# A change to a kernel

A Trainium2 kernel in Tile for eight cores. Each change is traced through the code before it is run; then its result is given, and at the end why.

## The inputs

From the reference program:

~~~python
kernel_name = 'mk_flamingo_gated_d1_seqx_r4_d4dccf'
~~~

The reference program's inputs, by name, type and shape, before any split over the cores:

~~~text
x: bfloat16 [4, 512, 512]
ctx_2048: bfloat16 [4, 1601, 512]
g_xattn: bfloat16 [1]
g_ffn: bfloat16 [1]
L0_ffn_w_gate: bfloat16 [512, 2048]
L0_ffn_w_up: bfloat16 [512, 2048]
L0_ffn_w_down: bfloat16 [2048, 512]
~~~

## The kernel

This version passes the check below.

~~~python
from contextlib import ExitStack
import numpy as np
import ml_dtypes
from concourse import bass, mybir
BF = mybir.dt.bfloat16
F32 = mybir.dt.float32
I32 = mybir.dt.int32
U16 = mybir.dt.uint16
ALU = mybir.AluOpType
ACT = mybir.ActivationFunctionType
ENG = mybir.EngineType
PSUM = bass.MemoryType.PSUM
SCALE = 1.0 / float(np.sqrt(32.0))
NKC = 13
MAGIC = 0x5F3759DF
def input_shard_spec():
    return {
        "x": (("core_a", "core_b"), None, None),
        "ctx_2048": (("core_a", "core_b"), None, None),
    }
def mask_table():
    p = np.arange(128)[:, None]
    pos = np.arange(128)
    loc = (3 - pos // 32) * 32 + pos % 32
    tabs = []
    for par in range(2):
        vis = lambda t: (p <= 2 * t[None, :] + par + 1).astype(np.float32)
        m = [np.tile(vis((loc + 32)[96:]), (1, 4)), np.tile(vis((loc - 32)[:96]), (1, 4)), np.tile(vis((loc - 96)[:32]), (1, 4))]
        tabs.append(np.concatenate(m, 1))
    return np.stack(tabs).astype(ml_dtypes.bfloat16)
def kernel(tc, ins, outs):
    nc = tc.nc
    x, ctx = ins["x"], ins["ctx_2048"]
    wg, wu, wd = ins["L0_ffn_w_gate"], ins["L0_ffn_w_up"], ins["L0_ffn_w_down"]
    out = outs[0]
    pid = nc.partition_id()
    par = nc.snap(pid % 2)
    table = nc.inline_tensor(mask_table(), name="masks")
    eye = nc.inline_tensor(np.eye(128, dtype=np.float32).astype(ml_dtypes.bfloat16), name="eye")
    with ExitStack() as es:
        one = es.enter_context(tc.tile_pool(name="one", bufs=1))
        ppool = es.enter_context(tc.tile_pool(name="pp", bufs=2))
        work = es.enter_context(tc.tile_pool(name="work", bufs=2))
        ps2 = es.enter_context(tc.tile_pool(name="ps2", bufs=2, space=PSUM))
        ps1 = es.enter_context(tc.tile_pool(name="ps1", bufs=1, space=PSUM))
        es.enter_context(tc.manual_schedule(engines={ENG.PE, ENG.Activation, ENG.SP}))
        xin = one.tile([128, 2, 2, 512], BF, name="xin")
        xv = x.rearrange("o (b a r two) d -> a r (o b) two d", b=2, a=4, two=2)
        C = one.tile([128, NKC, 512], BF, name="C")
        cv = ctx.rearrange("o s d -> (o s) d")
        ident = one.tile([128, 128], BF, name="ident")
        def load_x(eng, b, a):
            eng.dma_start(out=xin[32 * a:32 * a + 32, b], in_=xv[3 - a][:, b])
        def load_c(eng, a, b):
            eng.dma_start(out=C[:, a:b, :], in_=cv[a * 128:b * 128, :].rearrange("(k p) d -> p k d", p=128))
        load_x(nc.sync, 0, 0)
        load_x(nc.scalar, 0, 1)
        load_x(nc.sync, 0, 2)
        load_x(nc.scalar, 0, 3)
        load_c(nc.sync, 0, 2)
        nc.scalar.dma_start(out=ident[:], in_=eye[:])
        load_c(nc.sync, 2, 4)
        load_c(nc.scalar, 4, 6)
        cst = one.tile([128, 640], BF, name="cst")
        warm = one.tile([128, 2], F32, name="warm")
        nc.vector.memset(warm[:], 0.0)
        warm2 = one.tile([128, 2], F32, name="warm2")
        nc.scalar.activation(warm2[:], warm[:], ACT.Tanh)
        load_c(nc.sync, 6, 8)
        load_c(nc.sync, 8, 10)
        load_c(nc.sync, 10, 12)
        nc.gpsimd.memset(C[64:128, 12, :], 0.0)
        nc.sync.dma_start(out=C[:65, 12, :], in_=cv[1536:1601, :])
        for a in range(4):
            load_x(nc.sync, 1, a)
        nc.gpsimd.dma_start(out=cst[:], in_=table[:][bass.ds(par, 1)].rearrange("o p f -> (o p) f"))
        gx = one.tile([128, 2], BF, name="gx")
        nc.gpsimd.dma_start(out=gx[:, 0:1], in_=ins["g_xattn"][:].partition_broadcast(128))
        nc.gpsimd.dma_start(out=gx[:, 1:2], in_=ins["g_ffn"][:].partition_broadcast(128))
        Wg = one.tile([128, 4, 2048], BF, name="Wg")
        Wu = one.tile([128, 4, 2048], BF, name="Wu")
        Wd = one.tile([128, 4, 4, 512], BF, name="Wd")
        wgv = wg.rearrange("(k p) i -> p k i", p=128)
        wuv = wu.rearrange("(k p) i -> p k i", p=128)
        wdv = wd.rearrange("(s p c) d -> p s c d", p=128, c=4)
        for s in range(2):
            nc.sync.dma_start(out=Wg[:, 2 * s:2 * s + 2, :], in_=wgv[:, 2 * s:2 * s + 2, :])
            nc.sync.dma_start(out=Wu[:, 2 * s:2 * s + 2, :], in_=wuv[:, 2 * s:2 * s + 2, :])
        for s in range(2):
            nc.sync.dma_start(out=Wd[:, 2 * s:2 * s + 2], in_=wdv[:, 2 * s:2 * s + 2])
        V1 = one.tile([128, NKC, 16, 33], BF, name="V1")
        KT = one.tile([128, 4, NKC * 128], BF, name="KT")
        QT = one.tile([128, 4, 2, 4, 128], BF, name="QT")
        nc.vector.memset(QT[:, :, 0], 0.0)
        nc.gpsimd.memset(QT[:, :, 1], 0.0)
        nc.gpsimd.memset(V1[:, 0:12, :, 32:33], 1.0)
        nc.gpsimd.memset(V1[:, 12, :, 32:33], 0.0)
        nc.gpsimd.memset(V1[0:65, 12, :, 32:33], 1.0)
        P12 = [one.tile([128, 4, 128], BF, name=f"P12_{i}") for i in range(2)]
        for t in P12:
            nc.gpsimd.memset(t[:], 0.0)
        mh = one.tile([128, 1], F32, name="mh")
        nc.gpsimd.memset(mh[:], -0.5)
        tg = one.tile([128, 2], F32, name="tg")
        def v1_copy(k0, k1):
            nc.gpsimd.tensor_copy(V1[:, k0:k1, :, 0:32], C[:, k0:k1, :].rearrange("p k (h d) -> p k h d", d=32))
        def rsqrt_newton(v, name):
            ve = work.tile([128, 1], F32, name=name + "e")
            nc.vector.tensor_scalar(out=ve[:], in0=v, scalar1=1e-5, scalar2=None, op0=ALU.add)
            h = work.tile([128, 1], I32, name=name + "h")
            nc.vector.tensor_scalar(out=h[:], in0=ve[:].bitcast(I32), scalar1=1, scalar2=None, op0=ALU.logical_shift_right)
            y = work.tile([128, 1], F32, name=name + "y")
            nc.vector.tensor_scalar(out=y[:].bitcast(I32), in0=h[:], scalar1=-1.0, scalar2=float(MAGIC), op0=ALU.mult, op1=ALU.add)
            c = 1.0
            for i in range(3):
                u = work.tile([128, 1], F32, name=f"{name}u{i}")
                nc.vector.scalar_tensor_tensor(out=u[:], in0=y[:], scalar=ve[:, 0:1], in1=y[:], op0=ALU.mult, op1=ALU.mult)
                z = work.tile([128, 1], F32, name=f"{name}z{i}")
                nc.vector.scalar_tensor_tensor(out=z[:], in0=u[:], scalar=3.0 * c * c, in1=y[:], op0=ALU.subtract, op1=ALU.mult)
                y = z
                c = -2.0 * c ** 3
            r = work.tile([128, 1], F32, name=name + "r")
            nc.vector.tensor_scalar(out=r[:], in0=y[:], scalar1=1.0 / c, scalar2=None, op0=ALU.mult)
            return r
        def rsqrt_pow(v, name):
            ve = work.tile([128, 1], F32, name=name + "e")
            nc.vector.tensor_scalar(out=ve[:], in0=v, scalar1=1e-5, scalar2=None, op0=ALU.add)
            r = work.tile([128, 1], F32, name=name + "r")
            nc.gpsimd.tensor_tensor(out=r[:], in0=ve[:], in1=mh[:], op=ALU.pow)
            return r
        def ln1(b):
            st = work.tile([128, 6], F32, name="st")
            mv = work.tile([128, 2], F32, name="mv")
            nc.vector.bn_stats(st[:], xin[:, b, bass.ds(par, 1), :].rearrange("p o d -> p (o d)"))
            nc.vector.bn_aggr(mv[:], st[:])
            r = rsqrt_newton(mv[:, 1:2], f"ln1{b}")
            xn = work.tile([128, 512], BF, name="xn")
            nc.vector.tensor_scalar(out=xn[:], in0=xin[:, b, bass.ds(par, 1), :].rearrange("p o d -> p (o d)"), scalar1=mv[:, 0:1], scalar2=r[:, 0:1],
                                    op0=ALU.subtract, op1=ALU.mult)
            return xn
        def q_transposes(xn):
            tp = ps2.tile([128, 4, 128], BF, name="tp", tag="AV")
            for k in range(4):
                nc.tensor.transpose(tp[:, k, :], xn[:, k * 128:(k + 1) * 128], ident[:])
            return tp
        def k_transposes(i):
            n = min(2, NKC - 2 * i)
            T = ps1.tile([128, 2, 4, 128], BF, name="T", tag="GU"[i % 2])
            for kk in range(n):
                for hc in range(4):
                    nc.tensor.transpose(T[:, kk, hc, :], C[:, 2 * i + kk, hc * 128:(hc + 1) * 128], ident[:])
            return T
        def k_evac(i, T, lo, hi, eng):
            n = min(2, NKC - 2 * i)
            src = T[:, 0:n, lo:hi].rearrange("p k c f -> p c k f")
            dst = KT[:, lo:hi, 2 * i * 128:(2 * i + n) * 128].rearrange("p c (k f) -> p c k f", k=n)
            if eng is nc.scalar:
                nc.scalar.copy(dst, src)
            else:
                eng.tensor_copy(dst, src)
        x1 = [one.tile([128, 512], F32, name=f"x1_{b}") for b in range(2)]
        st2 = [one.tile([128, 4, 6], F32, name=f"st2_{b}") for b in range(2)]
        rc = one.tile([128, 2, 16, 1], F32, name="rc")
        steps = [(b, hc, g) for b in range(2) for hc in range(4) for g in range((10 + 2 * b) // 2)]
        Ptile, AVtile = {}, {}
        def step_scores(t):
            b, hc, g = steps[t]
            last = 8 + 2 * b
            if g == 0:
                Ptile[b, hc] = ppool.tile([128, 12, 512], BF, name="P")
            P = Ptile[b, hc]
            S = ps2.tile([128, 2, 512], F32, name="S", tag="S")
            for h in range(2):
                k = 2 * g + h
                if k <= last:
                    nc.tensor.matmul(S[:, h, :], KT[:, hc, k * 128:(k + 1) * 128], QT[:, hc, b].rearrange("p j q -> p (j q)"),
                                     start=True, stop=True)
                else:
                    nc.tensor.matmul(S[:, h, 0:384], KT[:, hc, k * 128:(k + 1) * 128], QT[:, hc, b, :, 0:96],
                                     start=True, stop=True, skip_group_check=True)
                    nc.tensor.matmul(S[:, h, 384:512], KT[:, hc, (k + 1) * 128:(k + 2) * 128], QT[:, hc, b, :, 0:32],
                                     start=True, stop=True, skip_group_check=True)
            nc.scalar.activation(P[:, 2 * g:2 * g + 2, :], S[:], ACT.Exp, scale=SCALE)
            if 2 * g == last:
                pa = P[:, last].rearrange("p (h q) -> p h q", h=4)[:, :, 96:128]
                nc.vector.tensor_tensor(out=pa, in0=pa, in1=cst[:, 0:128].rearrange("p (h q) -> p h q", h=4), op=ALU.mult)
                pb = P[:, last + 1, 0:384]
                nc.vector.tensor_tensor(out=pb, in0=pb, in1=cst[:, 128:512], op=ALU.mult)
                z = P12[hc % 2]
                nc.vector.tensor_tensor(out=z[:, :, 0:32], in0=P[:, last + 1, 384:512].rearrange("p (h q) -> p h q", h=4),
                                        in1=cst[:, 512:640].rearrange("p (h q) -> p h q", h=4), op=ALU.mult)
        def step_values(t):
            b, hc, g = steps[t]
            last = 8 + 2 * b
            if g == 0:
                AVtile[b, hc] = ps2.tile([128, 4, 33], F32, name="AV")
            AV, P, z = AVtile[b, hc], Ptile[b, hc], P12[hc % 2]
            for k in (2 * g, 2 * g + 1) if 2 * g < last else (last, last + 1, last + 2):
                for hh in range(4):
                    n = 128
                    if k <= last:
                        lhs = P[:, k, hh * 128:(hh + 1) * 128]
                    elif k == last + 1:
                        lhs, n = P[:, k, hh * 96:(hh + 1) * 96], 96
                    else:
                        lhs = z[:, hh, :]
                    nc.tensor.matmul(AV[0:n, hh, :], lhs, V1[:, k, hc * 4 + hh, :], start=(k == 0 and hh == 0),
                                     stop=(k == last + 2), skip_group_check=True)
            if 2 * g == last:
                r = rc[:, b, hc * 4:hc * 4 + 4]
                nc.vector.reciprocal(r, AV[:, :, 32:33])
                o1 = work.tile([128, 4, 32], F32, name="o1")
                nc.vector.tensor_tensor(out=o1[:], in0=AV[:, :, 0:32], in1=r.to_broadcast([128, 4, 32]), op=ALU.mult)
                sl = slice(hc * 128, (hc + 1) * 128)
                nc.vector.scalar_tensor_tensor(out=x1[b][:, sl], in0=o1[:].rearrange("p h d -> p (h d)"), scalar=tg[:, 0:1],
                                               in1=xin[:, b, bass.ds(par, 1), sl].rearrange("p o d -> p (o d)"), op0=ALU.mult, op1=ALU.add)
                nc.vector.bn_stats(st2[b][:, hc, :], x1[b][:, sl])
        hT, hs = {}, {}
        def ffn_in(b):
            m2 = work.tile([128, 2], F32, name="m2")
            nc.vector.bn_aggr(m2[:], st2[b][:])
            r2 = rsqrt_pow(m2[:, 1:2], "ln2")
            h2 = work.tile([128, 512], BF, name="h2")
            nc.vector.tensor_scalar(out=h2[:], in0=x1[b][:], scalar1=m2[:, 0:1], scalar2=r2[:, 0:1],
                                    op0=ALU.subtract, op1=ALU.mult)
            return h2
        def ffn_transpose(b, h2):
            tp = ps1.tile([128, 4, 128], BF, name="tp2", tag="G")
            for k in range(4):
                nc.tensor.transpose(tp[:, k, :], h2[:, k * 128:(k + 1) * 128], ident[:])
            hT[b] = work.tile([128, 4, 128], BF, name="hT")
            nc.vector.tensor_copy(hT[b][:], tp[:])
            hs[b] = work.tile([128, 4, 4, 128], BF, name="hs")
        def gate_up(b, s, wide):
            if wide:
                GU = ps2.tile([128, 2, 4, 128], F32, name="GU", tag="S")
                G, U = GU[:, 0], GU[:, 1]
            else:
                G = ps1.tile([128, 4, 128], F32, name="G", tag="G")[:]
                U = ps1.tile([128, 4, 128], F32, name="U", tag="U")[:]
            for ps, W in ((G, Wg), (U, Wu)):
                for c in range(4):
                    for k in range(4):
                        nc.tensor.matmul(ps[:, c, :], W[:, k, 512 * s + c:512 * s + 512:4], hT[b][:, k, :],
                                         start=(k == 0), stop=(k == 3), skip_group_check=True)
                    yield
            h = work.tile([128, 4, 128], BF, name="h")
            a = work.tile([128, 4, 128], BF, name="a")
            if b == 0:
                th = work.tile([128, 4, 128], BF, name="th")
                nc.scalar.activation(th[:], G, ACT.Tanh, scale=0.5)
                a1 = work.tile([128, 4, 128], F32, name="a1")
                nc.vector.scalar_tensor_tensor(out=a1[:], in0=th[:], scalar=1.0, in1=G, op0=ALU.add, op1=ALU.mult)
                nc.vector.tensor_tensor(out=h[:], in0=a1[:], in1=U, op=ALU.mult)
                nc.vector.tensor_scalar(out=a[:].bitcast(U16), in0=h[:].bitcast(U16), scalar1=0x7FFF, scalar2=None, op0=ALU.bitwise_and)
            else:
                a1 = work.tile([128, 4, 128], F32, name="a1")
                nc.scalar.activation(a1[:], G, ACT.Silu)
                nc.vector.tensor_tensor(out=h[:], in0=a1[:], in1=U, op=ALU.mult)
                nc.scalar.activation(a[:], h[:], ACT.Abs)
            M = work.tile([128, 2, 128], BF, name="M")
            m = work.tile([128, 2, 128], BF, name="m")
            nc.vector.tensor_tensor(out=M[:], in0=a[:, 0:2, :], in1=a[:, 2:4, :], op=ALU.max)
            nc.vector.tensor_tensor(out=m[:], in0=a[:, 0:2, :], in1=a[:, 2:4, :], op=ALU.min)
            t1 = work.tile([128, 2, 128], BF, name="t1")
            nc.vector.tensor_tensor(out=t1[:, 0, :], in0=M[:, 0, :], in1=M[:, 1, :], op=ALU.min)
            nc.vector.tensor_tensor(out=t1[:, 1, :], in0=m[:, 0, :], in1=m[:, 1, :], op=ALU.max)
            th2 = work.tile([128, 1, 128], BF, name="th2")
            nc.vector.tensor_tensor(out=th2[:, 0, :], in0=t1[:, 0, :], in1=t1[:, 1, :], op=ALU.max)
            ge = work.tile([128, 4, 128], BF, name="ge")
            nc.vector.tensor_tensor(out=ge[:], in0=a[:], in1=th2[:].to_broadcast([128, 4, 128]), op=ALU.is_ge)
            nc.vector.tensor_tensor(out=hs[b][:, s], in0=ge[:], in1=h[:], op=ALU.mult)
            yield
        def down(b, Y, s, lo, hi):
            for c in range(4):
                nc.tensor.matmul(Y[:, lo:hi], hs[b][:, s, c, :], Wd[:, s, c, lo:hi], start=(s == 0 and c == 0), stop=(s == 3 and c == 3))
        def send(res, n, name):
            every = one.tile([128, 8, n], BF, name="every" + name)
            with tc.collective(replica_groups=[list(range(8))], shared_outs=[every[:]], sems=1) as cc:
                inc = cc.remote_dma_broadcast_einops(every[:], res, remote_sem=cc.sems[0], repeat="R p f -> S p R f")
                cc.wait_inc(cc.sems[0], inc, acquire=[every[:]])
            return every
        def store(b, every, lo, hi):
            ov = out.rearrange("b (g a r two) d -> g a r b two d", g=2, a=4, two=2)
            for a in range(4):
                src = every[32 * a:32 * a + 32, :, 0:hi - lo].rearrange("p (b t) d -> p b t d", t=2)
                if hi - lo == 512:
                    nc.sync.dma_start(out=ov[b, 3 - a].rearrange("r b t d -> r b (t d)"), in_=src.rearrange("p b t d -> p b (t d)"))
                else:
                    for t, eng in enumerate((nc.sync, nc.scalar)):
                        eng.dma_start(out=ov[b, 3 - a][:, :, t, lo:hi], in_=src[:, :, t, :])
        xn0 = ln1(0)
        T = k_transposes(0)
        k_evac(0, T, 0, 1, nc.scalar)
        tp = q_transposes(xn0)
        for j in range(4):
            r = slice(32 * j, 32 * j + 32)
            if j % 2:
                nc.scalar.copy(QT[r, 0, 0, j, :], tp[r, 0])
            else:
                nc.vector.tensor_copy(QT[r, 0, 0, j, :], tp[r, 0])
        T1 = k_transposes(1)
        step_scores(0)
        k_evac(1, T1, 0, 4, nc.vector)
        k_evac(0, T, 1, 4, nc.vector)
        for j in range(4):
            r = slice(32 * j, 32 * j + 32)
            nc.vector.tensor_copy(QT[r, 1:4, 0, j, :], tp[r, 1:4])
        T2 = k_transposes(2)
        step_scores(1)
        k_evac(2, T2, 0, 4, nc.vector)
        for i in range(3):
            v1_copy(2 * i, 2 * i + 2)
        nc.scalar.activation(tg[:], gx[:], ACT.Tanh)
        nc.vector.tensor_scalar(out=tg[:, 1:2], in0=tg[:, 1:2], scalar1=0.5, scalar2=None, op0=ALU.mult)
        n = len(steps)
        late = None
        filler = iter(())
        h2 = {}
        every = {}
        for t in range(n):
            if t + 3 <= 6:
                Tn = k_transposes(t + 3)
                k_evac(t + 3, Tn, 0, 4, nc.vector)
                v1_copy(2 * t + 6, min(2 * t + 8, NKC))
            if t + 2 < n:
                step_scores(t + 2)
            if late is not None:
                step_values(late)
                late = None
            b, hc, g = steps[t]
            if 2 * g == 8 + 2 * b:
                late = t
            else:
                step_values(t)
            if t == 5:
                xn1 = ln1(1)
                warmp = work.tile([128, 1], F32, name="warmp")
                nc.gpsimd.tensor_tensor(out=warmp[:], in0=mh[:], in1=mh[:], op=ALU.mult)
                nc.gpsimd.tensor_tensor(out=warmp[:], in0=warmp[:], in1=mh[:], op=ALU.pow)
            if t == 7:
                tp = q_transposes(xn1)
                for j in range(4):
                    r = slice(32 * j, 32 * j + 32)
                    nc.vector.tensor_copy(QT[r, :, 1, j, :], tp[r])
            if t == 20:
                h2[0] = ffn_in(0)
            if t == 23:
                ffn_transpose(0, h2[0])
                def fill0():
                    for s in range(4):
                        yield from gate_up(0, s, False)
                filler = fill0()
            if t >= 25:
                next(filler, None)
                next(filler, None)
        step_values(late)
        for _ in filler:
            pass
        h2[1] = ffn_in(1)
        Y0 = ps2.tile([128, 512], F32, name="Y0", tag="AV")
        for s in range(3):
            down(0, Y0, s, 0, 512)
        ffn_transpose(1, h2[1])
        down(0, Y0, 3, 0, 512)
        res0 = one.tile([128, 512], BF, name="res0")
        nc.vector.scalar_tensor_tensor(out=res0[:], in0=Y0[:], scalar=tg[:, 1:2], in1=x1[0][:], op0=ALU.mult, op1=ALU.add)
        ev0 = send(res0[:], 512, "0")
        store(0, ev0, 0, 512)
        nc.vector.tensor_scalar(out=tg[:, 1:2], in0=tg[:, 1:2], scalar1=2.0, scalar2=None, op0=ALU.mult)
        for s in range(4):
            for _ in gate_up(1, s, True):
                pass
            if s == 3:
                Y1 = ps2.tile([128, 512], F32, name="Y1", tag="AV")
                for q in range(4):
                    down(1, Y1, q, 0, 256)
                for q in range(4):
                    down(1, Y1, q, 256, 512)
        res1 = one.tile([128, 2, 256], BF, name="res1")
        for i in range(2):
            sl = slice(256 * i, 256 * i + 256)
            nc.vector.scalar_tensor_tensor(out=res1[:, i], in0=Y1[:, sl], scalar=tg[:, 1:2], in1=x1[1][:, sl], op0=ALU.mult, op1=ALU.add)
            ev = send(res1[:, i], 256, f"1{i}")
            store(1, ev, 256 * i, 256 * i + 256)
~~~

## The check

Each version is built for the chip and then run in the instruction-level simulator with its race detector on. The run must end, and the outputs must be finite and agree with the reference within bounds. A version can fail by a data race, a semaphore race, a deadlock, NaN or inf, wrong values, a read of memory that it has not written, or a refusal by the build. The simulator fills memory that was never written with NaN and refuses most reads of bytes that still belong to an earlier tile. Tile gives a tile its slot at its first write; tiles of one tag take their slots in the order in which the code first writes them, while other ready work may be reordered; a deadlock over slots is found when the kernel is built.

## Change 1, to the kernel above

~~~diff
--- before.py
+++ after.py
@@ -4,7 +4,6 @@
 from concourse import bass, mybir
 BF = mybir.dt.bfloat16
 F32 = mybir.dt.float32
-I32 = mybir.dt.int32
 U16 = mybir.dt.uint16
 ALU = mybir.AluOpType
 ACT = mybir.ActivationFunctionType
@@ -12,7 +11,6 @@
 PSUM = bass.MemoryType.PSUM
 SCALE = 1.0 / float(np.sqrt(32.0))
 NKC = 13
-MAGIC = 0x5F3759DF
 def input_shard_spec():
     return {
         "x": (("core_a", "core_b"), None, None),
@@ -43,7 +41,7 @@
         work = es.enter_context(tc.tile_pool(name="work", bufs=2))
         ps2 = es.enter_context(tc.tile_pool(name="ps2", bufs=2, space=PSUM))
         ps1 = es.enter_context(tc.tile_pool(name="ps1", bufs=1, space=PSUM))
-        es.enter_context(tc.manual_schedule(engines={ENG.PE, ENG.Activation, ENG.SP}))
+        es.enter_context(tc.manual_schedule(engines={ENG.PE, ENG.Activation, ENG.DVE, ENG.SP}))
         xin = one.tile([128, 2, 2, 512], BF, name="xin")
         xv = x.rearrange("o (b a r two) d -> a r (o b) two d", b=2, a=4, two=2)
         C = one.tile([128, NKC, 512], BF, name="C")
@@ -62,10 +60,12 @@
         load_c(nc.sync, 2, 4)
         load_c(nc.scalar, 4, 6)
         cst = one.tile([128, 640], BF, name="cst")
-        warm = one.tile([128, 2], F32, name="warm")
-        nc.vector.memset(warm[:], 0.0)
+        mh = one.tile([128, 1], F32, name="mh")
+        nc.gpsimd.memset(mh[:], -0.5)
+        zero = one.tile([128, 512], BF, name="zero")
+        nc.vector.memset(zero[:], 0.0)
         warm2 = one.tile([128, 2], F32, name="warm2")
-        nc.scalar.activation(warm2[:], warm[:], ACT.Tanh)
+        nc.scalar.activation(warm2[:], zero[:, 0:2], ACT.Tanh)
         load_c(nc.sync, 6, 8)
         load_c(nc.sync, 8, 10)
         load_c(nc.sync, 10, 12)
@@ -99,30 +99,10 @@
         P12 = [one.tile([128, 4, 128], BF, name=f"P12_{i}") for i in range(2)]
         for t in P12:
             nc.gpsimd.memset(t[:], 0.0)
-        mh = one.tile([128, 1], F32, name="mh")
-        nc.gpsimd.memset(mh[:], -0.5)
         tg = one.tile([128, 2], F32, name="tg")
         def v1_copy(k0, k1):
             nc.gpsimd.tensor_copy(V1[:, k0:k1, :, 0:32], C[:, k0:k1, :].rearrange("p k (h d) -> p k h d", d=32))
-        def rsqrt_newton(v, name):
-            ve = work.tile([128, 1], F32, name=name + "e")
-            nc.vector.tensor_scalar(out=ve[:], in0=v, scalar1=1e-5, scalar2=None, op0=ALU.add)
-            h = work.tile([128, 1], I32, name=name + "h")
-            nc.vector.tensor_scalar(out=h[:], in0=ve[:].bitcast(I32), scalar1=1, scalar2=None, op0=ALU.logical_shift_right)
-            y = work.tile([128, 1], F32, name=name + "y")
-            nc.vector.tensor_scalar(out=y[:].bitcast(I32), in0=h[:], scalar1=-1.0, scalar2=float(MAGIC), op0=ALU.mult, op1=ALU.add)
-            c = 1.0
-            for i in range(3):
-                u = work.tile([128, 1], F32, name=f"{name}u{i}")
-                nc.vector.scalar_tensor_tensor(out=u[:], in0=y[:], scalar=ve[:, 0:1], in1=y[:], op0=ALU.mult, op1=ALU.mult)
-                z = work.tile([128, 1], F32, name=f"{name}z{i}")
-                nc.vector.scalar_tensor_tensor(out=z[:], in0=u[:], scalar=3.0 * c * c, in1=y[:], op0=ALU.subtract, op1=ALU.mult)
-                y = z
-                c = -2.0 * c ** 3
-            r = work.tile([128, 1], F32, name=name + "r")
-            nc.vector.tensor_scalar(out=r[:], in0=y[:], scalar1=1.0 / c, scalar2=None, op0=ALU.mult)
-            return r
-        def rsqrt_pow(v, name):
+        def rsqrt(v, name):
             ve = work.tile([128, 1], F32, name=name + "e")
             nc.vector.tensor_scalar(out=ve[:], in0=v, scalar1=1e-5, scalar2=None, op0=ALU.add)
             r = work.tile([128, 1], F32, name=name + "r")
@@ -133,7 +113,7 @@
             mv = work.tile([128, 2], F32, name="mv")
             nc.vector.bn_stats(st[:], xin[:, b, bass.ds(par, 1), :].rearrange("p o d -> p (o d)"))
             nc.vector.bn_aggr(mv[:], st[:])
-            r = rsqrt_newton(mv[:, 1:2], f"ln1{b}")
+            r = rsqrt(mv[:, 1:2], f"ln1{b}")
             xn = work.tile([128, 512], BF, name="xn")
             nc.vector.tensor_scalar(out=xn[:], in0=xin[:, b, bass.ds(par, 1), :].rearrange("p o d -> p (o d)"), scalar1=mv[:, 0:1], scalar2=r[:, 0:1],
                                     op0=ALU.subtract, op1=ALU.mult)
@@ -219,7 +199,7 @@
         def ffn_in(b):
             m2 = work.tile([128, 2], F32, name="m2")
             nc.vector.bn_aggr(m2[:], st2[b][:])
-            r2 = rsqrt_pow(m2[:, 1:2], "ln2")
+            r2 = rsqrt(m2[:, 1:2], "ln2")
             h2 = work.tile([128, 512], BF, name="h2")
             nc.vector.tensor_scalar(out=h2[:], in0=x1[b][:], scalar1=m2[:, 0:1], scalar2=r2[:, 0:1],
                                     op0=ALU.subtract, op1=ALU.mult)
@@ -231,46 +211,57 @@
             hT[b] = work.tile([128, 4, 128], BF, name="hT")
             nc.vector.tensor_copy(hT[b][:], tp[:])
             hs[b] = work.tile([128, 4, 4, 128], BF, name="hs")
-        def gate_up(b, s, wide):
+        def gate_up(b, s, wide, post):
             if wide:
                 GU = ps2.tile([128, 2, 4, 128], F32, name="GU", tag="S")
                 G, U = GU[:, 0], GU[:, 1]
             else:
                 G = ps1.tile([128, 4, 128], F32, name="G", tag="G")[:]
                 U = ps1.tile([128, 4, 128], F32, name="U", tag="U")[:]
+            h = work.tile([128, 4, 128], BF, name="h")
+            a = work.tile([128, 4, 128], BF, name="a")
+            a1 = work.tile([128, 4, 128], F32, name="a1")
+            th = work.tile([128, 4, 128], BF, name="th")
+            M = work.tile([128, 2, 128], BF, name="M")
+            m = work.tile([128, 2, 128], BF, name="m")
+            t1 = work.tile([128, 2, 128], BF, name="t1")
+            th2 = work.tile([128, 1, 128], BF, name="th2")
+            ge = work.tile([128, 4, 128], BF, name="ge")
+            silu = b == 1
+            def p0():
+                if silu:
+                    nc.scalar.activation(a1[:], G, ACT.Silu)
+                else:
+                    nc.scalar.activation(th[:], G, ACT.Tanh, scale=0.5)
+            def p1():
+                if not silu:
+                    nc.vector.scalar_tensor_tensor(out=a1[:], in0=th[:], scalar=1.0, in1=G, op0=ALU.add, op1=ALU.mult)
+            def p2():
+                nc.vector.tensor_tensor(out=h[:], in0=a1[:], in1=U, op=ALU.mult)
+                if silu:
+                    nc.scalar.activation(a[:], h[:], ACT.Abs)
+                else:
+                    nc.vector.tensor_scalar(out=a[:].bitcast(U16), in0=h[:].bitcast(U16), scalar1=0x7FFF, scalar2=None, op0=ALU.bitwise_and)
+            def p3():
+                nc.vector.tensor_tensor(out=M[:], in0=a[:, 0:2, :], in1=a[:, 2:4, :], op=ALU.max)
+                nc.vector.tensor_tensor(out=m[:], in0=a[:, 0:2, :], in1=a[:, 2:4, :], op=ALU.min)
+                nc.vector.tensor_tensor(out=t1[:, 0, :], in0=M[:, 0, :], in1=M[:, 1, :], op=ALU.min)
+                nc.vector.tensor_tensor(out=t1[:, 1, :], in0=m[:, 0, :], in1=m[:, 1, :], op=ALU.max)
+                nc.vector.tensor_tensor(out=th2[:, 0, :], in0=t1[:, 0, :], in1=t1[:, 1, :], op=ALU.max)
+            def p4():
+                nc.vector.tensor_tensor(out=ge[:], in0=a[:], in1=th2[:].to_broadcast([128, 4, 128]), op=ALU.is_ge)
+                nc.vector.tensor_tensor(out=hs[b][:, s], in0=ge[:], in1=h[:], op=ALU.mult)
             for ps, W in ((G, Wg), (U, Wu)):
                 for c in range(4):
                     for k in range(4):
                         nc.tensor.matmul(ps[:, c, :], W[:, k, 512 * s + c:512 * s + 512:4], hT[b][:, k, :],
                                          start=(k == 0), stop=(k == 3), skip_group_check=True)
+                    if c == 3:
+                        if W is Wg:
+                            post("g", p0, p1)
+                        else:
+                            post("u", p2, p3, p4)
                     yield
-            h = work.tile([128, 4, 128], BF, name="h")
-            a = work.tile([128, 4, 128], BF, name="a")
-            if b == 0:
-                th = work.tile([128, 4, 128], BF, name="th")
-                nc.scalar.activation(th[:], G, ACT.Tanh, scale=0.5)
-                a1 = work.tile([128, 4, 128], F32, name="a1")
-                nc.vector.scalar_tensor_tensor(out=a1[:], in0=th[:], scalar=1.0, in1=G, op0=ALU.add, op1=ALU.mult)
-                nc.vector.tensor_tensor(out=h[:], in0=a1[:], in1=U, op=ALU.mult)
-                nc.vector.tensor_scalar(out=a[:].bitcast(U16), in0=h[:].bitcast(U16), scalar1=0x7FFF, scalar2=None, op0=ALU.bitwise_and)
-            else:
-                a1 = work.tile([128, 4, 128], F32, name="a1")
-                nc.scalar.activation(a1[:], G, ACT.Silu)
-                nc.vector.tensor_tensor(out=h[:], in0=a1[:], in1=U, op=ALU.mult)
-                nc.scalar.activation(a[:], h[:], ACT.Abs)
-            M = work.tile([128, 2, 128], BF, name="M")
-            m = work.tile([128, 2, 128], BF, name="m")
-            nc.vector.tensor_tensor(out=M[:], in0=a[:, 0:2, :], in1=a[:, 2:4, :], op=ALU.max)
-            nc.vector.tensor_tensor(out=m[:], in0=a[:, 0:2, :], in1=a[:, 2:4, :], op=ALU.min)
-            t1 = work.tile([128, 2, 128], BF, name="t1")
-            nc.vector.tensor_tensor(out=t1[:, 0, :], in0=M[:, 0, :], in1=M[:, 1, :], op=ALU.min)
-            nc.vector.tensor_tensor(out=t1[:, 1, :], in0=m[:, 0, :], in1=m[:, 1, :], op=ALU.max)
-            th2 = work.tile([128, 1, 128], BF, name="th2")
-            nc.vector.tensor_tensor(out=th2[:, 0, :], in0=t1[:, 0, :], in1=t1[:, 1, :], op=ALU.max)
-            ge = work.tile([128, 4, 128], BF, name="ge")
-            nc.vector.tensor_tensor(out=ge[:], in0=a[:], in1=th2[:].to_broadcast([128, 4, 128]), op=ALU.is_ge)
-            nc.vector.tensor_tensor(out=hs[b][:, s], in0=ge[:], in1=h[:], op=ALU.mult)
-            yield
         def down(b, Y, s, lo, hi):
             for c in range(4):
                 nc.tensor.matmul(Y[:, lo:hi], hs[b][:, s, c, :], Wd[:, s, c, lo:hi], start=(s == 0 and c == 0), stop=(s == 3 and c == 3))
@@ -289,6 +280,9 @@
                 else:
                     for t, eng in enumerate((nc.sync, nc.scalar)):
                         eng.dma_start(out=ov[b, 3 - a][:, :, t, lo:hi], in_=src[:, :, t, :])
+        wp = ps1.tile([128, 4, 128], F32, name="wp", tag="U")
+        for i in range(12):
+            nc.tensor.matmul(wp[:].rearrange("p a b -> p (a b)"), zero[:, 0:128], zero[:], start=True, stop=True)
         xn0 = ln1(0)
         T = k_transposes(0)
         k_evac(0, T, 0, 1, nc.scalar)
@@ -299,26 +293,40 @@
                 nc.scalar.copy(QT[r, 0, 0, j, :], tp[r, 0])
             else:
                 nc.vector.tensor_copy(QT[r, 0, 0, j, :], tp[r, 0])
+        step_scores(0)
         T1 = k_transposes(1)
-        step_scores(0)
-        k_evac(1, T1, 0, 4, nc.vector)
+        k_evac(1, T1, 0, 1, nc.vector)
+        step_scores(1)
+        k_evac(1, T1, 1, 4, nc.vector)
         k_evac(0, T, 1, 4, nc.vector)
+        for i in range(3):
+            v1_copy(2 * i, 2 * i + 2)
+        nc.scalar.activation(tg[:], gx[:], ACT.Tanh)
+        T2 = k_transposes(2)
+        k_evac(2, T2, 0, 4, nc.vector)
         for j in range(4):
             r = slice(32 * j, 32 * j + 32)
             nc.vector.tensor_copy(QT[r, 1:4, 0, j, :], tp[r, 1:4])
-        T2 = k_transposes(2)
-        step_scores(1)
-        k_evac(2, T2, 0, 4, nc.vector)
-        for i in range(3):
-            v1_copy(2 * i, 2 * i + 2)
-        nc.scalar.activation(tg[:], gx[:], ACT.Tanh)
         nc.vector.tensor_scalar(out=tg[:, 1:2], in0=tg[:, 1:2], scalar1=0.5, scalar2=None, op0=ALU.mult)
         n = len(steps)
         late = None
         filler = iter(())
         h2 = {}
-        every = {}
+        agenda = {}
+        now = [0]
+        def post(kind, *fs):
+            t = now[0]
+            if kind == "g":
+                agenda.setdefault(t + 1, []).append(fs[0])
+                agenda.setdefault(t + 3, []).append(fs[1])
+            else:
+                for i, f in enumerate(fs):
+                    agenda.setdefault(t + 2 + i, []).append(f)
+        credit = 0.0
         for t in range(n):
+            now[0] = t
+            for f in agenda.pop(t, []):
+                f()
             if t + 3 <= 6:
                 Tn = k_transposes(t + 3)
                 k_evac(t + 3, Tn, 0, 4, nc.vector)
@@ -335,29 +343,34 @@
                 step_values(t)
             if t == 5:
                 xn1 = ln1(1)
-                warmp = work.tile([128, 1], F32, name="warmp")
-                nc.gpsimd.tensor_tensor(out=warmp[:], in0=mh[:], in1=mh[:], op=ALU.mult)
-                nc.gpsimd.tensor_tensor(out=warmp[:], in0=warmp[:], in1=mh[:], op=ALU.pow)
             if t == 7:
                 tp = q_transposes(xn1)
                 for j in range(4):
                     r = slice(32 * j, 32 * j + 32)
                     nc.vector.tensor_copy(QT[r, :, 1, j, :], tp[r])
-            if t == 20:
+            if t == 21:
                 h2[0] = ffn_in(0)
             if t == 23:
                 ffn_transpose(0, h2[0])
                 def fill0():
                     for s in range(4):
-                        yield from gate_up(0, s, False)
+                        yield from gate_up(0, s, False, post)
                 filler = fill0()
-            if t >= 25:
-                next(filler, None)
-                next(filler, None)
+            if t >= 24:
+                credit += 1.35
+                while credit >= 1:
+                    next(filler, None)
+                    credit -= 1
+        now[0] = n
         step_values(late)
+        for f in agenda.pop(n, []):
+            f()
         for _ in filler:
             pass
         h2[1] = ffn_in(1)
+        for t in sorted(agenda):
+            for f in agenda[t]:
+                f()
         Y0 = ps2.tile([128, 512], F32, name="Y0", tag="AV")
         for s in range(3):
             down(0, Y0, s, 0, 512)
@@ -368,15 +381,23 @@
         ev0 = send(res0[:], 512, "0")
         store(0, ev0, 0, 512)
         nc.vector.tensor_scalar(out=tg[:, 1:2], in0=tg[:, 1:2], scalar1=2.0, scalar2=None, op0=ALU.mult)
+        held = []
+        def post1(kind, *fs):
+            fs[0]()
+            if kind == "u":
+                for f in held:
+                    f()
+                held[:] = [fs[2]]
+                fs[1]()
         for s in range(4):
-            for _ in gate_up(1, s, True):
+            for _ in gate_up(1, s, True, post1):
                 pass
-            if s == 3:
-                Y1 = ps2.tile([128, 512], F32, name="Y1", tag="AV")
-                for q in range(4):
-                    down(1, Y1, q, 0, 256)
-                for q in range(4):
-                    down(1, Y1, q, 256, 512)
+        held[0]()
+        Y1 = ps2.tile([128, 512], F32, name="Y1", tag="AV")
+        for q in range(3):
+            down(1, Y1, q, 0, 512)
+        down(1, Y1, 3, 0, 256)
+        down(1, Y1, 3, 256, 512)
         res1 = one.tile([128, 2, 256], BF, name="res1")
         for i in range(2):
             sl = slice(256 * i, 256 * i + 256)
~~~

### Trace

1. Hunks in order.
 - `I32` and `MAGIC` go, and so does `rsqrt_newton`; `rsqrt_pow` becomes `rsqrt`, for both norms.
 - `ENG.DVE` joins `manual_schedule`.
 - `mh` moves up; `zero` [128,512] BF replaces `warm`.
 - `gate_up` takes `post`. Its tail is cut into `p0`..`p4`, handed to `post` after the fourth G chunk and the fourth U chunk; the last bare `yield` goes.
 - `wp`, PSUM tag "U", takes 12 matmuls of zeros.
 - The prologue is reordered around `step_scores(0)`, `step_scores(1)` and the evacuations.
 - `agenda`, `now`, `credit` are new; `ffn_in(0)` moves to t == 21; filler starts at t = 24 at 1.35 chunks per step; a drain of `agenda` follows the loop.
 - `post1` and `held` serve batch 1; `down(1, ...)` is regrouped.

2. Removed names. Do `I32`, `MAGIC`, `warm` or `every = {}` have a remaining reader? `I32` was used only in `rsqrt_newton`; `warm` only by the Tanh, which now reads `zero[:, 0:2]`, written by the memset above it. `send` makes its own `every`. `mh` is written by gpsimd before `ln1(0)`, and Tile orders that read. Nothing dangles.

3. PSUM. `wp` is 4*128*4 = 2048 bytes, one bank, on the one slot of "U". The Trainium skill (PSUM) limits one matmul output to a bank of 512 fp32; N = 512 meets it. `T1 = k_transposes(1)` is the next "U" tile, and needs only the matmuls of `wp` to end. Bank total: S 4, AV 2, G 1, U 1, which makes 8 as before.

4. Prologue with DVE now in code order. `step_scores(0)` needs KT chunks 0 and 1 of hc 0, from `k_evac(0, T, 0, 1, nc.scalar)`, and the QT copies above it. `step_scores(1)` is step (0,0,1), k = 2,3: `k_evac(1, T1, 0, 1, nc.vector)` stands just above it. T2 takes tag "G", held by T until `k_evac(0, T, 1, 4, nc.vector)`, which precedes it on DVE and waits on nothing later. No cycle forms. QT for hc 1..3 is first used by step 5, emitted at t = 3.

5. AV slots in the loop. At t = 7 `q_transposes` needs a slot: AV(0,0) was finished by `step_values(4)` at t = 5, so AV(0,1) and `tp` hold the two. AV(0,2) at t = 10 follows the QT copies of t = 7. `ffn_in(0)` at t = 21 comes after `step_values(19)` at t = 20, so all four parts of `st2[0]` are written.

6. Does the filler ask for G or U again before its last reader has been issued? Each s uses eight `next` calls: 4 for G (post "g" on the fourth), 4 for U (post "u" on the eighth). Cumulative calls are floor(1.35*(t-23)): t=24:1, 25:2, 26:4, 27:5, 28:6, 29:8, 30:9, 31:10, 32:12, 33:13, 34:14, 35:16, 36:17, 37:18, 38:20, 39:21, 40:22, 41:24, 42:25, 43:27 (or 26 by rounding).
 - s=0: call 4 at t=26 puts p0 at 27, p1 at 29. Call 8 at t=29 puts p2, p3, p4 at 31, 32, 33. G(1) starts with call 9 at t=30, after p1 at 29; U(1) with call 13 at t=33, after p2 at 31.
 - s=1: call 12 at t=32 gives p0 33, p1 35; call 16 at t=35 gives 37, 38, 39. G(2) is call 17 at t=36; U(2) call 21 at t=39. Both follow their readers.
 - s=2: call 20 at t=38 gives p0 39, p1 41; call 24 at t=41 gives p2 43, p3 44, p4 45. G(3) is call 25 at t=42, after 41.
 In these three trips p1 is always earlier than p2: 29 < 31, 35 < 37, 41 < 43. That margin comes from the three steps between the "g" post and the "u" post.

7. Last trip, s=3. Is that margin still there? At most 27 calls are made by t = 43, so call 28 (fourth G chunk, post "g") and calls 29 to 32 (U, post "u") all run in `for _ in filler:`. There `now[0] = n` is 44 and does not move.
 - `post("g", p0, p1)`: p0 at 45, `agenda.setdefault(t + 3, [])` puts p1 at 47.
 - `post("u", p2, p3, p4)`: `t + 2 + i` puts p2 at 46, p3 at 47, p4 at 48.
 Key 44 was popped before the filler drain; it held p3(2).

8. The drain is `for t in sorted(agenda): for f in agenda[t]: f()`.
 - 45: p4(2), p0(3): `th` of s=3 is written.
 - 46: p2(3): `nc.vector.tensor_tensor(out=h[:], in0=a1[:], in1=U, op=ALU.mult)`.
 - 47: p1(3): `nc.vector.scalar_tensor_tensor(out=a1[:], ...)`, then p3(3).
 - 48: p4(3).
 So p2 of s=3 reads `a1` before p1 of s=3, its only writer for b == 0 (`if not silu`), has been issued. Could another line write it? `a1` is a fresh `work.tile` per `gate_up` call, and p0 writes it only when `silu`. No other line writes it.

9. What does that read meet? Tile derives dependencies from code order, so the read has no producer to wait on, and the later write becomes a write after read. With DVE in code order the scheduler cannot swap them. The tile has had no first write, so no slot by a write; the two slots of tag `a1` last held the tiles of s=1 and s=2 of batch 0. The read finds bytes of an earlier tile or unwritten memory. If the builder instead waits for a slot that only p1's write can give, DVE order would make that a cycle; the printed lines favour the plain read without a write.

10. Does rounding of `credit` rescue it? 20*1.35 = 27 is the ceiling, one short of 28, so both posts stay at now = 44 on every outcome. It is Python at build time, identical on all cores.

11. Remaining places. `post1`: for "g" only `fs[0]` (p0, Silu) runs; p1 is empty for batch 1, so skipping it is harmless. For "u" p2 runs, then the held p4 of the previous s, then p3; `held[0]()` ends s=3 before `down`. `a`, `h` of two successive s live at once in two buffers: p2(s+1) writes the second while p4(s) reads the first, and p4(s) precedes p2(s+2). `down(1, Y1, q, 0, 512)` sets `start` over the whole bank once at q=0, c=0, and the halves of q=3 come with no further `start`, but the first half already ends with `stop` at c=3, ahead of the second half's matmuls into the same bank.

12. Weighing. A fault stands, certain on every schedule: in the final drain p2 of batch 0, s=3 is issued one key before p1, and reads `a1` unwritten. The forecast is a refused read of memory not written or still of another tile; a slot deadlock or a builder refusal is the lesser possibility.

Verdict before the run: it reads memory that it has not written, or goes out of bounds (chance of passing: 3 in 100).

### Result

The version read memory that it had not written, or went out of bounds.

~~~text
concourse.bass_interp.WorkerFailure: Worker process crashed during simulation: 1 (exit code 1), 2 (exit code 1), 3 (exit code 1), 4 (exit code 1), 5 (exit code 1), 6 (exit code 1), 7 (exit code 1), 8 (exit code 1)
Worker 1 raised RuntimeError: Attempt to read data for sbuf tensor a1_1128 (id: 88) accessed memory that's potentially conflicting with
- a1_851 (line 223, id: 67)
(The other workers' errors are in this exception's `raised`, and on stderr.)
~~~

## Why change 1 failed

Another version passed the same check. Against the failing version:

~~~diff
--- before.py
+++ after.py
@@ -318,7 +318,7 @@
             t = now[0]
             if kind == "g":
                 agenda.setdefault(t + 1, []).append(fs[0])
-                agenda.setdefault(t + 3, []).append(fs[1])
+                agenda.setdefault(t + 2, []).append(fs[1])
             else:
                 for i, f in enumerate(fs):
                     agenda.setdefault(t + 2 + i, []).append(f)
@@ -393,14 +393,13 @@
             for _ in gate_up(1, s, True, post1):
                 pass
         held[0]()
-        Y1 = ps2.tile([128, 512], F32, name="Y1", tag="AV")
-        for q in range(3):
-            down(1, Y1, q, 0, 512)
-        down(1, Y1, 3, 0, 256)
-        down(1, Y1, 3, 256, 512)
+        Y1 = [ps2.tile([128, 512], F32, name=f"Y1{i}", tag="AV") for i in range(2)]
+        for q in range(4):
+            for i in range(2):
+                down(1, Y1[i], q, 256 * i, 256 * i + 256)
         res1 = one.tile([128, 2, 256], BF, name="res1")
         for i in range(2):
             sl = slice(256 * i, 256 * i + 256)
-            nc.vector.scalar_tensor_tensor(out=res1[:, i], in0=Y1[:, sl], scalar=tg[:, 1:2], in1=x1[1][:, sl], op0=ALU.mult, op1=ALU.add)
+            nc.vector.scalar_tensor_tensor(out=res1[:, i], in0=Y1[i][:, sl], scalar=tg[:, 1:2], in1=x1[1][:, sl], op0=ALU.mult, op1=ALU.add)
             ev = send(res1[:, i], 256, f"1{i}")
             store(1, ev, 256 * i, 256 * i + 256)
~~~

The deciding rule is in the code: the drain runs callbacks in key order, and nothing else puts `p1` before `p2`. At 1.35 calls per step the loop makes at most 27 filler calls over t = 24..43. The fourth G chunk of s=3 is call 28, so both its posts run in `for _ in filler:` with `now[0] = n` = 44. `agenda.setdefault(t + 3, [])` puts `p1` at 47, while `agenda.setdefault(t + 2 + i, [])` puts `p2` at 46. `for t in sorted(agenda):` therefore issues `in0=a1[:]` before the only line that writes that `a1` for batch 0.

The tile had no write of its own when read. The message names `a1_1128` against `a1_851`; with `bufs=2` these are likely the tiles of s=3 and s=1, which share a slot.

With `t + 2`, `p1` also lands at 46. It is appended first, because the "g" post precedes the "u" post, so the write precedes the read. That cures the order rather than silencing the check. The `Y1` split does not bear on this read of `a1`.

By the code a chip would be harmed (not run): the product would use stale `a1`, and `hs[0]` for s=3 would be wrong. In the passing kernel the write stands inline just above the read.

The trace in hindsight. Steps 7 and 8 decided it: both posts at 44, then keys 46 and 47 sorted. The recount agrees: 44 steps, calls 26 or 27 at t = 43, `p1` before `p2` at 29/31, 35/37 and 41/43, and 47 after 46 in the last trip.



Step 9 left two doubts open. The result settles both: the read met bytes of an earlier `a1` tile, and no slot cycle was reported by the build. Step 9's remark on how the builder treats a read without a producer was a guess; the message agrees with it. No second fault was named.

To carry over. When straight-line code is turned into callbacks on a step-keyed agenda, run the last trip with the step counter frozen after the loop, and check that each tile's writer still sorts before its reader.
